# A change to a kernel

A Trainium2 kernel in raw Bass. Each change is traced through the code before it is run; then its result is given, and at the end why.

## The inputs

From the reference program:

~~~python
kernel_name = 'mk_perceiver_d2_seqx_r2_9aad09'
~~~

The reference program's inputs, by name, type and shape:

~~~text
x: float32 [16, 64, 512]
ctx_512: float32 [16, 1601, 256]
L0_xattn_Wq: float32 [512, 512]
L0_xattn_bq: float32 [512]
L0_xattn_Wk: float32 [256, 512]
L0_xattn_bk: float32 [512]
L0_xattn_Wv: float32 [256, 512]
L0_xattn_bv: float32 [512]
L0_xattn_Wo: float32 [512, 512]
L0_xattn_bo: float32 [512]
L0_attn_W_logA: float32 [16, 1, 32]
L0_attn_b_logA: float32 [16, 1]
L0_attn_W_XBC: float32 [16, 160, 32]
L0_attn_b_XBC: float32 [16, 160]
L0_attn_W_gate: float32 [16, 32, 32]
L0_attn_b_gate: float32 [16, 32]
L0_attn_W_out: float32 [512, 512]
L0_attn_b_out: float32 [512]
L0_ffn_router_w: float32 [16, 512]
L0_ffn_router_b: float32 [16]
L0_ffn_w1: float32 [2048, 512]
L0_ffn_b1: float32 [2048]
L0_ffn_w2: float32 [512, 2048]
L0_ffn_b2: float32 [512]
L1_xattn_Wq: float32 [512, 512]
L1_xattn_bq: float32 [512]
L1_xattn_Wk: float32 [256, 512]
L1_xattn_bk: float32 [512]
L1_xattn_Wv: float32 [256, 512]
L1_xattn_bv: float32 [512]
L1_attn_Wq: float32 [512, 64]
L1_attn_Wk: float32 [512, 64]
L1_attn_Wv: float32 [512, 512]
L1_ffn_w_gate: float32 [1536, 512]
L1_ffn_w_up: float32 [1536, 512]
L1_ffn_w_down: float32 [512, 1536]
~~~

## The kernel

This version passes the check below. Parts that the changes do not touch are left out, as marked.

~~~python
from contextlib import ExitStack
import numpy as np
import concourse.bass as bass
from concourse import mybir
F32 = mybir.dt.float32
BF16 = mybir.dt.bfloat16
I16 = mybir.dt.int16
U16 = mybir.dt.uint16
ALU = mybir.AluOpType
ACT = mybir.ActivationFunctionType
AX = mybir.AxisListType.X
P = 128
B, L, D = 16, 64, 512
TOK = B * L
NT = TOK // P
# ... lines 16 to 18 left out
H, DH = 16, D // 16
# ... lines 20 to 24 left out
QW = 401
QUARTERS = [(0, QW)] + [(QW + (QW - 1) * c, QW - 1) for c in range(3)]
NKP = 4 * QW
PTILES = [(n, min(P, NKP - n)) for n in range(0, NKP, P)]
# ... lines 29 to 38 left out
QMAX = 32767.0
class Kit:
    def __init__(self, nc, d, out):
# ... lines 42 to 45 left out
        self.picks = nc.dram_tensor("head_picks", (P, H * P), BF16, kind="Internal").ap()
        self.w1 = nc.dram_tensor("ffn_w1_parts", (4, P, 2, KD, 512), BF16, kind="Internal").ap()
        self.w2 = nc.dram_tensor("ffn_w2_parts", (P, 2, NB, D), BF16, kind="Internal").ap()
        self.queries = nc.dram_tensor("q_rows", (B, P // 4, 4 * 2 * KD * L), BF16, kind="Internal").ap()
        self.scratch = {n: nc.dram_tensor(f"parts_{n}", (P, 2, WCOLS), BF16, kind="Internal").ap()
                        for n in Dequant.MATRICES}
    def sb(self, ctx, name, shape, dt=F32):
        return ctx.enter_context(self.nc.sbuf_tensor(name, shape, dt))
    def ps(self, ctx, name, shape, dt=F32):
        return ctx.enter_context(self.nc.psum_tensor(name, shape, dt))
    def sem(self, ctx, name):
        self.used.append(self.nc.alloc_semaphore(name=name))
        return self.used[-1]
# ... lines 59 to 73 left out
class Norm:
    def __init__(self, k, ctx, name, x, ident, banks, xT, loaded=None, xhat=None, split=None, home=None):
        self.split = split
        self.x, self.ident, self.banks, self.xT = x, ident, banks, xT
# ... lines 78 to 99 left out
    def small_on_vector(self, dve):
        before = NT if self.loaded else 0
# ... lines 102 to 112 left out
        dve.reciprocal(r, root).then_inc(self.s_var, 1)
        dve.wait_ge(self.s_var, 2)
        dve.tensor_tensor(u, r, r, ALU.mult).then_inc(self.s_var, 1)
        dve.wait_ge(self.s_var, 3)
        dve.tensor_tensor(u, u, ve, ALU.mult).then_inc(self.s_var, 1)
        dve.wait_ge(self.s_var, 4)
        dve.tensor_scalar(u, u, -0.5, 1.5, ALU.mult, ALU.add).then_inc(self.s_var, 1)
        dve.wait_ge(self.s_var, 5)
        dve.tensor_tensor(self.rstd[:, :, 0], r, u, ALU.mult).then_inc(self.s_var, 1)
        dve.wait_ge(self.s_var, 6)
    def hat_on_vector(self, dve, tiles):
        for t in tiles:
            dve.tensor_scalar(self.xhat[:, t, :], self.x[:, t, :], self.meanvar[:, t, 0:1],
                              self.rstd[:, t, :], ALU.subtract, ALU.mult).then_inc(self.s_hat, 1)
# ... lines 127 to 156 left out
class SharedNorm(Norm):
# ... lines 158 to 190 left out
    def on_vector(self, dve):
        self.small_on_vector(dve)
        dve.scalar_tensor_tensor(self.shift[:], self.meanvar[:, :, 0], -1.0, self.rstd[:, :, 0], ALU.mult,
                                 ALU.mult).then_inc(self.s_shift, 1)
# ... lines 195 to 200 left out
for _kind, _n in (("K", 0), ("K", 1), ("V", 0), ("K", 2), ("V", 1), ("K", 3), ("V", 2), ("V", 3)):
    if _kind == "K":
        PROJ += [("K", _n, m) for m in range(KD)]
    else:
        PROJ += [("V", (min(P * t + P, NKP) - 1) // QW, t) for t in ((0, 1, 2), (3, 4, 5), (6, 7, 8), (9, 10, 11, 12))[_n]]
# ... lines 206 to 211 left out
NPT = len(PTILES)
NKT = NPT * P
# ... lines 214 to 216 left out
def batch_plan(b):
    slots = []
    for p in range(NPAIR if b < B else 4):
        steps = [("proj", n) for n in range(*SLICES[p])] if b < B - 1 else []
        if b == B - 1:
            steps.append(("tile", p - 1) if p else ("bias", 0))
        if 2 <= NPAIR * b + p < NPAIR * B + 2:
# ... lines 224 to 226 left out
        if b == B and p == 3:
# ... lines 228 to 230 left out
PLANS = [batch_plan(b) for b in range(B + 1)]
# ... lines 232 to 234 left out
def ring_events(b, p):
    g = RING_BASE[b] + sum(1 for s in PLANS[b][:p] for e in s if e[0] != "pv")
    groups = 0
    for e in PLANS[b][p]:
        if e[0] == "pv":
            yield e, None, False
        else:
            yield e, g, groups == EXP_AFTER and b < B
# ... lines 243 to 246 left out
def cross0_batches(k, ident, tri, low, qT, wk, wv, bk, catT, bvT, wo):
    nc, d = k.nc, k.d
    with ExitStack() as ctx:
        stage = k.sb(ctx, "x0_stage", [P, 2, KC, QW])
        chi = k.sb(ctx, "x0_ctx_hi", [P, KC, NKP], BF16)
        clo = k.sb(ctx, "x0_ctx_lo", [P, KC, NKP], BF16)
        qp = k.sb(ctx, "x0_q_rows", [P, 2, 4, 2, KD, L], BF16)
        kT = k.sb(ctx, "x0_kT", [P, 2, 2, KD, NKP], BF16)
        v = k.sb(ctx, "x0_v", [P, 2, NPT, H, 2, DH], BF16)
        prob = k.sb(ctx, "x0_prob", [P, 2, NKP])
# ... lines 257 to 263 left out
        ph_of = [a[:, 0:2 * NKT].bitcast(BF16).rearrange("p (u h n) -> p u h n", u=2, h=2) for a in homes]
        sums_of = [a[:, 2 * NKT:2 * NKT + NPAIR * L].rearrange("p (a q) -> p a q", a=NPAIR) for a in homes]
        shares_of = [a[:, 2 * NKT + NPAIR * L:2 * NKT + NPAIR * L + 4 * L] for a in homes]
# ... lines 267 to 270 left out
        home_x = k.x
# ... lines 272 to 284 left out
        picks = pT[:].rearrange("p u h t n -> p (u h t n)")[:, 0:H * P].rearrange("p (h n) -> p h n", h=H)
# ... lines 286 to 296 left out
        s_pick = k.sem(ctx, "q0_picks_set")
        s_kept = k.sem(ctx, "q0_picks_kept")
# ... lines 299 to 306 left out
        spilled = k.sem(ctx, "x0_q_spilled")
# ... lines 308 to 310 left out
        set_ph = k.sem(ctx, "x0_prob_pad_set")
# ... lines 312 to 314 left out
        hi_done = k.sem(ctx, "x0_hi_done")
        ring_free = k.sem(ctx, "x0_ring_free")
        s_done = k.sem(ctx, "x0_scores_done")
        max_done = k.sem(ctx, "x0_max_done")
        exp_done = k.sem(ctx, "x0_exp_done")
        ph_done = k.sem(ctx, "x0_prob_high_done")
        pl_done = k.sem(ctx, "x0_prob_low_done")
        pl_last = k.sem(ctx, "x0_last_prob_low_done")
        th_in = [k.sem(ctx, f"x0_turned_high_in{n}") for n in range(2)]
        tl_in = [k.sem(ctx, f"x0_turned_low_in{n}") for n in range(2)]
        pv_done = k.sem(ctx, "x0_pv_done")
        inv_done = k.sem(ctx, "x0_inv_done")
        sum_done = k.sem(ctx, "x0_sum_done")
# ... lines 328 to 334 stand in the diff
        PAIRS = NPAIR * B
        LAST = PAIRS - NPAIR
# ... lines 337 to 343 stand in the diff
                if b >= B:
                    return
                if ready is not None:
                    sp.wait_ge(clo_done, ready)
                n0, n = QUARTERS[c]
                sp.dma_start(stage[:, c % 2, :, 0:n], ctxT[:, b, :, n0:n0 + n]).then_inc(ctx_in[c % 2], 16)
            def load_queries(b, free):
                if b >= B:
                    return
                if free is not None:
                    sp.wait_ge(s_done, free)
                for r in range(4):
                    sp.dma_start(qp[32 * r:32 * r + 32, b % 2].rearrange("p a h m q -> p (a h m q)"),
                                 k.queries[b]).then_inc(qp_in[b % 2], 16)
            xv = d["x"].rearrange("(t p) n -> p t n", p=P)
            for n in range(2):
                sp.dma_start(x[:, 4 * n:4 * n + 4, :], xv[:, 4 * n:4 * n + 4, :]).then_inc(s_x[n], 16)
            sp.dma_start(wkf, d["L0_xattn_Wk"].rearrange("(j p) n -> p j n", p=P)).then_inc(s_wkv, 16)
            sp.dma_start(wvf, d["L0_xattn_Wv"].rearrange("(j p) n -> p j n", p=P)).then_inc(s_wkv, 16)
            sp.dma_start(bk[:], d["L0_xattn_bk"]).then_inc(s_wkv, 16)
            sp.dma_start(wq, d["L0_xattn_Wq"].rearrange("(j p) n -> p j n", p=P)).then_inc(s_w, 16)
            sp.dma_start(bq, d["L0_xattn_bq"]).then_inc(s_w, 16)
            load_chunk(0, 0, None)
            load_chunk(0, 1, None)
# ... lines 368 to 376 stand in the diff
                             qT[32 * a:32 * a + 32].rearrange("p b h m q -> p b (h m q)")).then_inc(spilled, 16)
            sp.wait_ge(spilled, 64)
            load_queries(0, None)
            load_queries(1, None)
            load_chunk(1, 0, 3)
            load_chunk(1, 1, 4)
# ... lines 383 to 388 stand in the diff
                    u = g % 2
                    sp.wait_ge(ph_done, g + 1)
                    if g >= 2:
                        sp.wait_ge(pv_done, g - 1)
                    ph = ph_of[g >= LAST]
                    sp.dma_start(pT[:, u, 0], ph[:, u, 0], transpose=True).then_inc(th_in[u], 16)
                    if g < PAIRS - 1:
                        sp.wait_ge(pl_done, g + 1)
                    else:
                        sp.wait_ge(pl_last, 1)
                    sp.dma_start(pT[:, u, 1], ph[:, u, 1], transpose=True).then_inc(tl_in[u], 16)
                    if g == LAST - 3:
                        sp.wait_ge(clo_done, 4 * B)
                        sp.dma_start(bo, d["L0_xattn_bo"].partition_broadcast(P)).then_inc(bo_in, 16)
                    if g == LAST + 2:
                        sp.wait_ge(ring_free, OUT + 1)
                        for n in range(2):
# ... lines 406 to 412 stand in the diff
                        load_queries(b + 1, NPAIR * b)
                    if p == 3:
                        load_chunk(b + 2, 1, 4 * b + 8)
                    if p == 6:
                        load_chunk(b + 2, 2, 4 * b + 9)
                    if p == 7:
# ... lines 419 to 425 stand in the diff
            pool.memset(ident[:], 0.0).then_inc(s_const, 1)
            pool.wait_ge(s_const, 1)
            pool.affine_select(out=ident[:], in_=ident[:], compare_op=ALU.not_equal, fill=1.0, base=0,
                               pattern=[[-1, P]], channel_multiplier=1).then_inc(s_ident, 1)
            for c in range(1, 4):
                pad = slice(QW * c + QW - 1, QW * c + QW)
                pool.memset(chi[:, :, pad], 0.0).then_inc(set_done, 1)
                pool.memset(clo[:, :, pad], 0.0).then_inc(set_done, 1)
            pool.memset(zero[:], 0.0).then_inc(set_done, 1)
            pool.wait_ge(set_done, 7)
            def high_part(b, c, ready):
                n = QUARTERS[c][1]
                pool.wait_ge(ctx_in[c % 2], 16 * (2 * b + (c // 2 + 1)))
                pool.wait_ge(ring_full, ready)
                pool.tensor_tensor(chi[:, :, QW * c:QW * c + n], stage[:, c % 2, :, 0:n],
                                   zero[:].unsqueeze(2).broadcast_to([P, KC, n]), ALU.add).then_inc(chi_done, 1)
            def low_part(b, c):
                n = QUARTERS[c][1]
                at = slice(QW * c, QW * c + n)
                pool.wait_ge(chi_done, 4 * b + c + 1)
                pool.tensor_tensor(clo[:, :, at], stage[:, c % 2, :, 0:n], chi[:, :, at],
# ... lines 447 to 452 stand in the diff
                pool.affine_select(out=picks, in_=picks, compare_op=ALU.not_equal, fill=1.0, base=-32 * n,
                                   pattern=[[-1, H], [0, P]], channel_multiplier=1).then_inc(s_pick, 1)
            pool.memset(tri[:], 1.0).then_inc(s_const, 1)
            pool.memset(low[:], 0.0).then_inc(s_const, 1)
            pool.wait_ge(s_const, 3)
            pool.affine_select(out=tri[:], in_=tri[:], compare_op=ALU.is_ge, fill=0.0, base=0,
                               pattern=[[1, P]], channel_multiplier=-1).then_inc(s_const, 1)
            pool.wait_ge(s_const, 4)
            pool.affine_select(out=tri[:, L:P], in_=tri[:, L:P], compare_op=ALU.is_ge, fill=0.0, base=-L,
                               pattern=[[0, P - L]], channel_multiplier=1).then_inc(s_const, 1)
            pool.affine_select(out=low[:], in_=low[:], compare_op=ALU.is_ge, fill=FAR, base=0,
                               pattern=[[-1, P]], channel_multiplier=1).then_inc(s_const, 1)
# ... lines 465 to 474 stand in the diff
            splits = {0: [("high", 1, 2)], 1: [("low", 1, 2)], 2: [("high", 1, 3)], 3: [("low", 1, 3)],
                      5: [("high", 2, 0)], 6: [("low", 2, 0)], 7: [("high", 2, 1), ("low", 2, 1)]}
            for b in range(B):
                for p in range(NPAIR):
                    g = NPAIR * b + p
                    for part, ahead, c in splits.get(p, ()):
                        if b + ahead < B:
                            if part == "high":
                                high_part(b + ahead, c, ring_number(b + ahead - 1, LAST_USE[c]) + 1)
                            else:
                                low_part(b + ahead, c)
                    if g == PAIRS - 1:
# ... lines 487 to 490 left out
                    ph = ph_of[g >= LAST]
                    pool.tensor_tensor(ph[:, g % 2, 1, 0:NKP], prob[:, g % 2, :], ph[:, g % 2, 0, 0:NKP],
                                       ALU.subtract).then_inc(pl_done, 1)
        @block.tensor
        def _(pe):
# ... lines 496 to 548 left out
            def bias_row(g):
# ... lines 550 to 552 left out
                for i in range(4):
                    last_i = pe.matmul(ring[g % RING][:], bvT[:, i:i + 1].broadcast_to([P, P]), wo[:, i, :],
# ... lines 555 to 563 left out
            def folded(b, g):
# ... lines 565 to 569 left out
                for r in range(2):
                    pe.matmul(ring[g % RING][L * r:L * r + L, 0:4 * L], fold[:].rearrange("p h d -> p (h d)"),
                              sums_of[b == B - 1][:, r::2, :], start=True, stop=True)
                for n in range(4):
                    for r in range(2):
                        for h in range(2):
                            pair = (NPAIR * b + 2 * n + r) % NINV
                            rows = slice(L * r + DH * h, L * r + DH * h + DH)
                            last = pe.matmul(ring[g % RING][rows, 4 * L + L * n:4 * L + L * n + L],
                                             rinv[:, pair:pair + 1].broadcast_to([P, DH]), ident[:, L * h:L * h + L],
# ... lines 580 to 597 left out
            for b, plan in enumerate(PLANS):
                for p in range(len(plan)):
                    if b < B:
                        scores_of(b, p)
                    for e, g, _ in ring_events(b, p):
# ... lines 603 to 609 left out
                        elif e[0] == "out":
                            if e[1] == B - 1:
                                k.keep_busy(pe, ident, score[:, 0:512], 8)
                            folded(e[1], g)
                            if e[1] == B - 1:
# ... lines 615 to 620 left out
        def _(act):
# ... lines 622 to 639 left out
            def high(g):
# ... lines 641 to 643 left out
                elif g == 0:
                    act.wait_ge(set_ph, 4)
                nc.scalar.copy(ph_of[g >= LAST][:, g % 2, 0, 0:NKP], prob[:, g % 2, :]).then_inc(ph_done, 1)
# ... lines 647 to 650 left out
            for b, plan in enumerate(PLANS):
                for p in range(len(plan)):
                    pair = NPAIR * b + p
                    todo = [exps, high] if b < B else []
                    seen = 0
                    for e, g, vector in ring_events(b, p):
# ... lines 657 to 662 left out
                        if e[0] == "out" and b == B - 1:
# ... lines 664 to 666 left out
                        if e[0] == "out":
                            act.wait_ge(hi_done, g)
                            act.wait_ge(ring_full, g + 1)
                            nc.scalar.copy(shares_of[e[1] == B - 1], ring[g % RING][:, 4 * L:8 * L]).then_inc(hi_done, 1)
# ... lines 671 to 678 left out
        def _(dve):
# ... lines 680 to 696 left out
                dve.wait_ge(hi_done, g + 1)
                if kind == "K":
                    n0, w = QW * c, QUARTERS[c][1]
                    dve.scalar_tensor_tensor(
                        kT[:, par, 1, m, n0:n0 + w], ring[g % RING][:, 0:w],
                        bk[:, KD * turned(c) + m:KD * turned(c) + m + 1],
                        kT[:, par, 0, m, n0:n0 + w], ALU.add, ALU.subtract).then_inc(ring_free, 1)
                else:
                    kw = PTILES[m][1]
                    dve.tensor_tensor(v[0:kw, par, m, :, 1, :],
                                      ring[g % RING][0:kw, :].rearrange("p (h d) -> p h d", h=H),
                                      v[0:kw, par, m, :, 0, :], ALU.subtract).then_inc(ring_free, 1)
            def inverse(g):
# ... lines 710 to 716 stand in the diff
                                  ALU.add).then_inc(x_done, 1)
                if t < NT - 1:
                    k.tile_stats(dve, home_x, t, (x_done, t + 1))
                else:
                    dve.wait_ge(x_done, NT)
            def summed(g):
                dve.wait_ge(pv_done, g + 1)
                dve.tensor_reduce(sums_of[g >= LAST][:, g % NPAIR, :], pv[:, 0:2 * L].rearrange("p (s q) -> p q s", s=2), AX,
                                  ALU.add).then_inc(sum_done, 1)
            def low_of_last():
                u = (PAIRS - 1) % 2
                dve.wait_ge(ph_done, PAIRS)
                dve.wait_ge(tl_in[u], 16 * (PAIRS // 2 - 1))
                ph = ph_of[1]
                dve.tensor_tensor(ph[:, u, 1, 0:NKP], prob[:, u, :], ph[:, u, 0, 0:NKP],
                                  ALU.subtract).then_inc(pl_last, 1)
            half = ident[:].rearrange("p (h s d) -> p h s d", h=2, s=2)
            norm.on_vector(dve)
            dve.wait_ge(s_ident, 1)
            dve.tensor_tensor(fold[:], half[:, :, 0, :], half[:, :, 1, :], ALU.add).then_inc(fold_set, 1)
# ... lines 737 to 744 left out
            for n, (m, c) in enumerate(qgroups):
                dve.wait_ge(s_q, n + 1)
                dve.tensor_scalar(qf[:, n % 2, :], quarter[2 + n % 2], bq[:, m:m + 1], float(DH) ** -0.5,
                                  ALU.add, ALU.mult).then_inc(s_qf, 1)
# ... lines 749 to 756 left out
            for c in range(1, 4):
                dve.memset(score[:, 512 * c + QW - 1:512 * c + QW], FAR).then_inc(set_pad, 1)
            dve.wait_ge(set_pad, 3)
            for n in range(NPROJ):
                project_lo(n, 0, n)
            for b, plan in enumerate(PLANS):
                for p in range(len(plan)):
                    pair = NPAIR * b + p
                    if b < B:
                        dve.wait_ge(s_done, pair + 1)
                        dve.tensor_reduce(nmax[:, pair % 2:pair % 2 + 1], scores, mybir.AxisListType.XY, ALU.max,
                                          negate=True).then_inc(max_done, 1)
                    if 3 <= pair < PAIRS + 3:
# ... lines 770 to 777 stand in the diff
                            if vector:
                                project_hi(e[1], 1 - b % 2, g)
                            project_lo(e[1], 1 - b % 2, g)
                        elif e[0] == "out":
                            dve.wait_ge(hi_done, g + 1)
                            dve.tensor_tensor(catT[:, :, L * e[1]:L * e[1] + L],
                                              ring[g % RING][:, 0:4 * L].rearrange("p (n q) -> p n q", n=4),
                                              shares_of[e[1] == B - 1].rearrange("p (n q) -> p n q", n=4), ALU.mult).then_inc(ring_free, 1)
                        elif e[0] in ("tile", "bias"):
                            t = e[1]
                            if e[0] == "bias":
                                dve.wait_ge(bo_in, 16)
                            elif t == 0:
                                dve.wait_ge(ring_free, BIAS + 1)
                            dve.wait_ge(ring_full, g + 1)
                            to, to_add = (kept[t], bo) if t < NT - 1 else (home_x[:, t, :], home_x[:, t, :])
                            if e[0] == "bias":
                                to, to_add = bo, bo
                            for n, done in ((0, hi_done), (D // 2, ring_free)):
                                w = slice(n, n + D // 2)
                                dve.tensor_tensor(to[:, w], ring[g % RING][:, w], to_add[:, w], ALU.add).then_inc(done, 1)
# ... lines 799 to 806 stand in the diff
NS = 64
XA = P + 4
SETS = (6, 0, 2)
def state_space(k, ident, tri, x):
    nc, d = k.nc, k.d
    with ExitStack() as ctx:
        xT = k.sb(ctx, "m_xT", [P, KD, TOK])
        wB = k.sb(ctx, "m_wB", [P, KD, NS])
        wC = k.sb(ctx, "m_wC", [P, KD, NS])
        wXA = k.sb(ctx, "m_wXA", [P, KD, XA])
        wG = k.sb(ctx, "m_wG", [P, KD, P])
        wO = k.sb(ctx, "m_wO", [P, KD, D])
        bB = k.sb(ctx, "m_bB", [P, 2, NPAIR])
# ... lines 820 to 843 left out
        banks = [two[n // 2][:, 512 * (n % 2):512 * (n % 2) + 512] for n in range(8)]
# ... lines 845 to 886 left out
        def _(pool):
# ... lines 888 to 891 left out
            for i in range(16):
# ... lines 893 to 896 left out
                pool.tensor_tensor(fw_parts[:, u, 0], fw[:, u], zero[:].broadcast_to([P, 1024]), ALU.add).then_inc(s_fhi, 1)
# ... lines 898 to 900 left out
        def _(sp):
# ... lines 902 to 911 left out
            sp.dma_start(sel3[:].rearrange("p h n -> p (h n)"), k.picks).then_inc(s_sel3, 16)
# ... lines 913 to 942 left out
        def _(pe):
# ... lines 944 to 965 left out
            for n, (w, g, c) in enumerate(steps):
# ... lines 967 to 971 left out
                for a in range(4):
                    r, half = slice(32 * a, 32 * a + 32), NS * ((a + c) % 2)
                    last = pe.matmul(banks[SETS[n % 3] + a // 2][half:half + NS, :], (wB, wC)[w][r, g, :],
# ... lines 975 to 1003 left out
            for n, (t, g) in enumerate(units):
# ... lines 1005 to 1016 left out
                for a in range(4):
                    half = NS * ((a + t // 4) % 2)
                    r = slice(half, half + NS)
# ... lines 1020 to 1058 left out
        def _(dve):
# ... lines 1060 to 1074 left out
            dve.tensor_scalar(barred[:], tri[:].unsqueeze(1).broadcast_to([P, 4, P]), -BARRED, BARRED,
                              ALU.mult, ALU.add).then_inc(s_bar, 1)
            dve.wait_ge(s_c, 1)
            for n in range(2):
# ... lines 1079 to 1089 left out
                dve.tensor_scalar(minus3[part_rows, c], cum3[part_rows, c], -1.0, None, ALU.mult).then_inc(s_cumT, 1)
# ... lines 1091 to 1095 left out
            def gated(n):
                t, g = units[n]
                dve.wait_ge(s_y, n + 1)
                dve.tensor_tensor(yg[:, g, t * P:(t + 1) * P], banks[6 + n % 2][:, 0:P],
                                  gT[:, g, t * P:(t + 1) * P], ALU.mult).then_inc(s_yg, 1)
            def mixed(n):
# ... lines 1102 to 1105 left out
                for r in range(2):
                    last = dve.tensor_tensor(mix[:, n % 2, r::2, :], dec[:, n % 2, r::2, :],
                                             banks[2 + 2 * (n % 2) + r][:, 0:2 * P].rearrange("p (a i) -> p a i", a=2),
                                             ALU.mult)
# ... lines 1110 to 1128 left out
def block_ffn(k, ident, x, wqk, bqk):
    nc, d = k.nc, k.d
    with ExitStack() as ctx:
# ... lines 1132 to 1158 left out
        banks = [k.ps(ctx, f"f_bank{n}", [P, 512]) for n in range(8)]
# ... lines 1160 to 1185 left out
        AHEAD = 4
        hidden_banks = [banks[n] for n in (3, 4, 5, 7, 2, 6)]
        @block.sync
        def _(sp):
# ... lines 1190 to 1193 left out
            sp.dma_start(sel[:].rearrange("p h n -> p (h n)"), k.picks[0:NB]).then_inc(s_in, 16)
# ... lines 1195 to 1222 left out
        def _(pe):
# ... lines 1224 to 1260 left out
            for n in range(AHEAD - 1):
                hidden(n)
            turned_masks(0)
            hidden(AHEAD - 1)
            pe.wait_ge(s_mtc, 1)
            for n in range(AHEAD):
                masks(n)
            for n in range(AHEAD, len(groups)):
# ... lines 1269 to 1330 left out
        def _(dve):
# ... lines 1332 to 1335 left out
            dve.tensor_reduce(order[:, 0, :], lower[:], AX, ALU.add).then_inc(s_order, 1)
            def tiles(c):
                return slice(4 * c, 4 * c + 4)
            def wide(a):
                return a.unsqueeze(2).broadcast_to([P, 4, NB])
            def softmax(c):
                dve.wait_ge(s_r, c + 1)
                z, p, s = logit[:, tiles(c), :], prob[:, tiles(c), :], stat[:, :, tiles(c)]
                dve.tensor_tensor(z, banks[2 + 4 * c][:, 0:4 * NB].rearrange("p (t n) -> p t n", t=4),
                                  rb[:].unsqueeze(1).broadcast_to([P, 4, NB]), ALU.add).then_inc(s_v[c], 1)
                dve.wait_ge(s_v[c], 1)
                dve.tensor_reduce(s[:, 0], z, AX, ALU.max).then_inc(s_v[c], 1)
# ... lines 1348 to 1350 left out
                dve.tensor_reduce(s[:, 1], p, AX, ALU.add).then_inc(s_v[c], 1)
                dve.wait_ge(s_v[c], 4)
                dve.reciprocal(s[:, 2], s[:, 1]).then_inc(s_v[c], 1)
                dve.wait_ge(s_v[c], 5)
                dve.tensor_tensor(p, p, wide(s[:, 2]), ALU.mult).then_inc(s_v[c], 1)
            def compared(c):
                p = prob[:, tiles(c), :]
                dve.wait_ge(s_v[c], 6)
                dve.tensor_tensor(beats[:, 0], p.unsqueeze(2).broadcast_to([P, 4, NB, NB]),
                                  p.unsqueeze(3).broadcast_to([P, 4, NB, NB]), ALU.is_ge).then_inc(s_v[c], 1)
            def below(c):
                dve.wait_ge(s_v[c], 7)
                dve.tensor_tensor(beats[:, 1], beats[:, 0], lower[:].unsqueeze(1).broadcast_to([P, 4, NB, NB]),
                                  ALU.mult).then_inc(s_v[c], 1)
            def beaten(c):
                dve.wait_ge(s_v[c], 8)
                dve.tensor_reduce(rank[:, 0, tiles(c), :], beats[:, 1], AX, ALU.add).then_inc(s_v[c], 1)
            def beating(c):
                dve.wait_ge(s_v[c], 8)
                dve.tensor_reduce(rank[:, 1, tiles(c), :], beats[:, 1].rearrange("p t i j -> p t j i"), AX,
                                  ALU.add).then_inc(s_v[c], 1)
            def masked_of(c):
# ... lines 1373 to 1377 left out
                dve.scalar_tensor_tensor(mask[:, tiles(c), :], rank[:, 2, tiles(c), :], float(NB - 1 - TOPK),
                                         order[:].broadcast_to([P, 4, NB]), ALU.add, ALU.is_lt).then_inc(s_v[c], 1)
            def turned_mask(c):
                dve.wait_ge(s_mtt, c + 1)
                dve.tensor_scalar(maskT[:, 512 * c:512 * c + 512], banks[c][0:NB, :], -1.0, OFF,
                                  ALU.add, ALU.mult).then_inc(s_mtc, 1)
# ... lines 1384 to 1431 left out
        banks = [k.ps(ctx, f"yq_bank{n}", [P, 512]) for n in range(8)]
# ... lines 1433 to 1495 left out
def cross1_batches(k, ident, x, qk, cq, cT, cT_in, cn, cn_in):
    nc, d = k.nc, k.d
    with ExitStack() as ctx:
# ... lines 1499 to 1644 left out
        def _(dve):
            def tile(u, par, scores, products):
                if scores:
                    dve.wait_ge(s_s, u + 1)
                    dve.tensor_reduce(stat[:, par, 0:1], score[:, 0:NK], AX, ALU.max).then_inc(s_m, 1)
# ... lines 1650 to 1657 left out
                if products:
                    other = 1 - par
                    dve.wait_ge(s_e, u)
                    dve.reciprocal(rinv[:], stat[:, other, 3:4]).then_inc(s_inv, 1)
                    dve.wait_ge(s_inv, u)
                    dve.wait_ge(s_pv, u)
                    dve.tensor_scalar(o[:], pv[:, 0:CD], rinv[:], None, ALU.mult).then_inc(s_o, 1)
# ... lines 1665 to 1673 left out
def self1(k, ident, low, x, wug, wd, w_in):
    nc, d = k.nc, k.d
    with ExitStack() as ctx:
# ... lines 1677 to 1685 left out
        banks = [k.ps(ctx, f"s_bank{n}", [P, 512]) for n in range(8)]
# ... lines 1687 to 1792 left out
        def _(dve):
# ... lines 1794 to 1798 left out
            for c in range(2):
                part = slice(HALF * c, HALF * c + HALF)
                dve.wait_ge(s_s, c + 1)
                dve.tensor_tensor(sc[:, part, :], banks[4 + c][:].rearrange("p (t n) -> p t n", t=HALF),
                                  low[:].unsqueeze(1).broadcast_to([P, HALF, P]), ALU.add).then_inc(s_sc, 1)
                dve.wait_ge(s_sc, c + 1)
                dve.tensor_reduce(stat[:, 0, part], sc[:, part, :], AX, ALU.max).then_inc(s_m, 1)
                dve.wait_ge(s_m, c + 1)
                dve.tensor_scalar(stat[:, 1, part], stat[:, 0, part], -float(DQ) ** -0.5, None, ALU.mult).then_inc(s_b, 1)
# ... lines 1808 to 1812 left out
            dve.reciprocal(stat[:, 3, :], stat[:, 2, :]).then_inc(s_r, 1)
            dve.wait_ge(s_r, 1)
            for t in range(NT):
                dve.wait_ge(s_o, t + 1)
                dve.scalar_tensor_tensor(x[:, t, :], banks[2 + t % 2][:], stat[:, 3, t:t + 1], x[:, t, :],
                                         ALU.mult, ALU.add).then_inc(s_x, 1)
                k.tile_stats(dve, x, t, (s_x, t + 1))
NF = 1536
MF = NF // P
QB = 32
WCOLS = NF * D // P
class Dequant:
# ... lines 1825 to 1827 left out
    FIRST = 5
    def __init__(self, k, ctx, stage):
# ... lines 1830 to 1837 left out
        self.s_unit = k.sem(ctx, "w_units")
# ... lines 1839 to 1844 left out
        for n, name in enumerate(self.MATRICES):
            src = k.d[name].rearrange("(o p) c -> p o c", p=P)
            for a in range(MF):
                j, og = (a // (MF // 4), a % (MF // 4)) if n < 2 else (a, 0)
# ... lines 1849 to 1851 left out
    def front_at(self, i):
        if i < self.EARLY:
            return self.FIRST + 27 * i // self.EARLY
# ... lines 1855 to 1892 left out
    def front_on_vector(self, dve, i):
# ... lines 1894 to 1899 left out
        dve.tensor_reduce(s, blocks, AX, ALU.max, apply_absolute_value=True).then_inc(self.s_unit, 1)
        dve.wait_ge(self.s_unit, 6 * i + 1)
        dve.tensor_scalar(s, s, 1.0 / 7.0, 1e-12, ALU.mult, ALU.max).then_inc(self.s_unit, 1)
        dve.wait_ge(self.s_unit, 6 * i + 2)
        dve.reciprocal(inv, s).then_inc(self.s_unit, 1)
        dve.wait_ge(self.s_unit, 6 * i + 3)
        dve.tensor_tensor(blocks, blocks, inv.unsqueeze(2).broadcast_to([P, 512 // QB, QB]),
                          ALU.mult).then_inc(self.s_unit, 1)
# ... lines 1908 to 1911 left out
    def multiply_on_gpsimd(self, pool, i):
        blocks = self.w[:, i % self.SLOTS, :].rearrange("p (b n) -> p b n", n=QB)
        pool.wait_ge(self.s_unit, 6 * i + 6)
        pool.tensor_tensor(blocks, blocks, self.scale[:, i % self.SLOTS, 0].unsqueeze(2).broadcast_to([P, 512 // QB, QB]),
                           ALU.mult).then_inc(self.s_back, 1)
# ... lines 1917 to 1925 left out
def quant_ffn(k, ident, x, wug, wd, s_w):
    nc, d = k.nc, k.d
    with ExitStack() as ctx:
        up = k.sb(ctx, "g_up", [P, MF, TOK])
        gate = k.sb(ctx, "g_gate", [P, MF, TOK])
# ... lines 1931 to 1934 left out
        osplit = wug[:].rearrange("p a b n -> p (a b n)").rearrange("p (h m n) -> p h m n", h=2, m=MF)
        NB_T = 4
        tmp = wug[:, 1].rearrange("p h n -> p (h n)").bitcast(F32)[:, 0:NB_T * TOK].rearrange("p (a n) -> p a n", a=NB_T)
        whole = [a[:].rearrange("p m n -> p (m n)").bitcast(I16).rearrange("p (m n s) -> p m n s", m=MF, s=2)[:, :, :, 0]
                 for a in (up, gate)]
        fraction = tmp.rearrange("p a n -> p (a n)").bitcast(U16).rearrange("p (a n s) -> p a n s", a=NB_T, s=2)[:, :, :, 0]
        amax = k.sb(ctx, "g_amax", [P, 5, 2 * MF])
        peak = k.sb(ctx, "g_peak", [P, 5, 2])
        unit = k.sb(ctx, "g_unit", [P, 5, 4])
        big = k.sb(ctx, "g_round", [P, 1])
        shift = k.sb(ctx, "g_shift", [P, NT])
        banks = [k.ps(ctx, f"g_bank{n}", [P, 512]) for n in range(8)]
# ... lines 1947 to 1949 left out
        s_spread = k.sem(ctx, "g_peak_spread")
        s_peak = k.sem(ctx, "g_peak")
        s_all = k.sem(ctx, "g_peak_all")
        s_unit = k.sem(ctx, "g_unit")
# ... lines 1954 to 1963 left out
        s_am2 = k.sem(ctx, "g_product_absmax")
        s_h1 = k.sem(ctx, "g_silu_rounded")
        s_h2 = k.sem(ctx, "g_hidden_out")
        s_am3 = k.sem(ctx, "g_out_absmax")
        s_o1 = k.sem(ctx, "g_out_rounded")
        s_oh = k.sem(ctx, "g_out_high")
        s_ol = k.sem(ctx, "g_out_low")
        s_y = k.sem(ctx, "g_y_full")
        s_x = k.sem(ctx, "g_x_done")
        s_st = k.sem(ctx, "g_stored")
        norm = Norm(k, ctx, "g", x, ident, banks, None, xhat=xhat)
        block = ctx.enter_context(nc.Block())
        groups = [(1, m + a, c) for m in range(0, MF, 2) for c in range(2) for a in range(2)]
# ... lines 1977 to 1985 stand in the diff
            out = k.out.rearrange("(t p) n -> p t n", p=P)
            for t in range(NT):
                sp.wait_ge(s_x, t + 1)
                sp.dma_start(out[:, t, :], x[:, t, :]).then_inc(s_st, 16)
            sp.wait_ge(s_st, 16 * NT)
        @block.gpsimd
        def _(pool):
            pool.memset(big[:], ROUND).then_inc(s_big, 1)
            pool.wait_ge(s_peak, 1)
            pool.partition_all_reduce(peak[:, 0, 1:2], peak[:, 0, 0:1], P, bass.bass_isa.ReduceOp.max).then_inc(s_all, 1)
        @block.tensor
# ... lines 1997 to 2003 stand in the diff
                norm.turn_on_tensor(pe, t, (norm.s_hat, t + 1) if t < NT // 2 else (s_hat2, t - NT // 2 + 1))
            pe.wait_ge(norm.s_xT, 1)
            k.keep_busy(pe, ident, banks[0], 18)
            for n, (w, m, c) in enumerate(groups):
                if n in (0, 2):
                    pe.wait_ge(s_xl, NT // 2 if n == 0 else NT)
                if n in (0, half):
                    pe.wait_ge(s_w[w], 16)
                if n >= NB_G:
                    pe.wait_ge(s_am, n - NB_G + 1)
                wt = wug[:, w].rearrange("p h (j n) -> p h j n", j=KD)
                for i, (hw, hx) in enumerate(TERMS):
                    for j in range(KD):
                        last = pe.matmul(banks[2 + n % NB_G][:], wt[:, hw, j, m * P:(m + 1) * P],
                                         xs[:, hx, j, 512 * c:512 * c + 512],
                                         start=(i == 0 and j == 0), stop=(i == 2 and j == KD - 1))
# ... lines 2020 to 2027 stand in the diff
            pe.wait_ge(s_unit, 13)
            pe.wait_ge(s_w[2], 16)
            for n, (m, at) in enumerate(HALVES):
                pe.wait_ge(s_ol, n + 1)
                for t in range(at.start // P, at.stop // P):
                    for i, (hh, hw) in enumerate(TERMS):
                        last = pe.matmul(banks[t][:], osplit[:, hh, m, t * P:(t + 1) * P], wd[:, hw, m, :],
                                         start=(m == 0 and i == 0), stop=(m == MF - 1 and i == 2))
                    if m == MF - 1:
                        last.then_inc(s_y, 1)
        @block.scalar
        def _(act):
# ... lines 2040 to 2047 left out
            for t in range(NT):
                act.wait_ge(norm.s_turned, t + 1)
                nc.scalar.activation(uT[:, :, t * P:(t + 1) * P], banks[t][:].rearrange("p (j n) -> p j n", j=KD),
                                     ACT.Identity, bias=big[:], scale=unit[:, 0, 1:2]).then_inc(norm.s_xT, 1)
            def hidden(n):
                w, m, c = groups[n]
                act.wait_ge(s_ug, n + 1)
                nc.scalar.mul((up, gate)[w][:, m, 512 * c:512 * c + 512], banks[2 + n % NB_G][:],
                              unit[:, 0, 0:1]).then_inc(s_ugc, 1)
            def rounded(dst, src, n, done):
                nc.scalar.activation(dst, src, ACT.Identity, bias=big[:], scale=unit[:, n, 1:2]).then_inc(done, 1)
            def chain(c):
                if c < MF:
# ... lines 2061 to 2063 left out
                if 1 <= c <= MF:
# ... lines 2065 to 2068 left out
                    nc.scalar.activation(tmp[:, i % NB_T, :], whole[1][:, i, :], ACT.Sigmoid,
                                         scale=unit[:, 1, 0:1]).then_inc(s_sg, 1)
# ... lines 2071 to 2074 left out
            for n in range(half):
                hidden(n)
            for m in range(MF):
                hidden(half + 2 * m)
                hidden(half + 2 * m + 1)
                for c in STEPS[m]:
                    chain(c)
            for m in range(AHEAD):
                silu(m)
            act.wait_ge(s_unit, 10)
            for m in range(MF):
                rounded(up[:, m, :], up[:, m, :], 3, s_u1)
                if 1 <= m and AHEAD + m - 1 < MF:
                    silu(AHEAD + m - 1)
            act.wait_ge(s_unit, 15)
            for m, at in HALVES:
                rounded(gate[:, m, at], gate[:, m, at], 4, s_o1)
        @block.vector
        def _(dve):
            def peak_of(n, a):
# ... lines 2095 to 2101 stand in the diff
                dve.wait_ge(s_unit, count)
                dve.reciprocal(unit[:, n, 1:2], unit[:, n, 0:1]).then_inc(s_unit, 1)
            norm.small_on_vector(dve)
            dve.scalar_tensor_tensor(shift[:], norm.meanvar[:, :, 0], -1.0, norm.rstd[:, :, 0], ALU.mult,
                                     ALU.mult).then_inc(s_shift, 1)
            norm.hat_on_vector(dve, range(NT // 2))
            dve.wait_ge(norm.s_hat, NT // 2)
            for n, done in ((0, norm.s_hat), (1, s_hat2)):
                dve.wait_ge(done, NT // 2)
                part = slice(NT // 2 * n, NT // 2 * n + NT // 2)
                dve.tensor_reduce(amax[:, 0, part], xhat[:, part, :], AX, ALU.max,
                                  apply_absolute_value=True).then_inc(s_am2, 1)
            dve.wait_ge(s_am2, 2)
            peak_of(0, amax[:, 0, 0:NT])
            dve.wait_ge(s_all, 1)
# ... lines 2117 to 2124 left out
            def absmax(n):
                w, m, c = groups[n]
                dve.wait_ge(s_ugc, n + 1)
                dve.tensor_reduce(amax[:, 3 - 2 * w, 2 * m + c:2 * m + c + 1], (up, gate)[w][:, m, 512 * c:512 * c + 512],
                                  AX, ALU.max, apply_absolute_value=True).then_inc(s_am, 1)
            for n in range(half):
                absmax(n)
            dve.wait_ge(s_am, half)
            peak_of(1, amax[:, 1, :])
            absmax(half)
            whole_peak(1)
            unit_of(1, 3)
            def chain(c):
                if 2 <= c <= MF + 1:
                    i = c - 2
                    dve.wait_ge(s_sg, i + 1)
                    dve.tensor_scalar(tmp[:, i % NB_T, :], tmp[:, i % NB_T, :], 65535.0 / 65536.0, ROUND / 65536.0,
                                      ALU.min, ALU.add).then_inc(s_s2, 1)
                    dve.wait_ge(s_s2, i + 1)
                    dve.tensor_tensor(gate[:, i, :], fraction[:, i % NB_T, :], whole[1][:, i, :],
                                      ALU.mult).then_inc(s_gs, 1)
                if c >= 3:
                    i = c - 3
                    dve.wait_ge(s_gs, i + 1)
                    dve.tensor_reduce(amax[:, 2, i:i + 1], gate[:, i, :], AX, ALU.max,
                                      apply_absolute_value=True).then_inc(s_am2, 1)
            for m in range(MF):
# ... lines 2152 to 2176 stand in the diff
            dve.tensor_tensor(unit[:, 3, 2:3], unit[:, 2, 0:1], unit[:, 3, 0:1], ALU.mult).then_inc(s_unit, 1)
            dve.wait_ge(s_unit, 11)
            dve.tensor_scalar(unit[:, 3, 3:4], unit[:, 3, 2:3], 1.0 / QMAX, None, ALU.mult).then_inc(s_unit, 1)
            def out_peak(m):
                dve.tensor_reduce(amax[:, 4, m:m + 1], gate[:, m, :], AX, ALU.max,
                                  apply_absolute_value=True).then_inc(s_am3, 1)
            for m in range(MF):
                dve.wait_ge(s_h1, m + 1)
                dve.wait_ge(s_u1, m + 1)
                dve.tensor_tensor(gate[:, m, :], whole[1][:, m, :], whole[0][:, m, :], ALU.mult).then_inc(s_h2, 1)
                dve.wait_ge(s_h2, m + 1)
                out_peak(m)
            dve.wait_ge(s_am3, MF)
            peak_of(4, amax[:, 4, 0:MF])
            whole_peak(4)
            dve.wait_ge(s_unit, 12)
            dve.tensor_scalar(unit[:, 4, 0:1], peak[:, 4, 1:2], unit[:, 3, 3:4], 1e-12, ALU.mult,
                              ALU.max).then_inc(s_unit, 1)
            dve.wait_ge(s_unit, 13)
            dve.reciprocal(unit[:, 4, 2:3], unit[:, 4, 0:1]).then_inc(s_unit, 1)
            dve.wait_ge(s_unit, 14)
            dve.tensor_tensor(unit[:, 4, 1:2], unit[:, 4, 2:3], unit[:, 3, 2:3], ALU.mult).then_inc(s_unit, 1)
# ... lines 2199 to 2204 left out
            for t in range(NT):
                dve.wait_ge(s_y, t + 1)
                dve.scalar_tensor_tensor(x[:, t, :], banks[t][:], unit[:, 4, 0:1], x[:, t, :], ALU.mult,
                                         ALU.add).then_inc(s_x, 1)
def cross0(k, ident, tri, low, x):
    d = k.d
    with ExitStack() as c0:
        catT = k.sb(c0, "catT", [P, 4, TOK])
        bvT = k.sb(c0, "bvT", [P, 4])
        qT = x[:].rearrange("p t n -> p (t n)").bitcast(BF16).rearrange("p (b h m q) -> p b h m q", b=B, h=2, m=KD)
# ... lines 2215 to 2219 left out
def build(nc, d, out):
    k = Kit(nc, d, out)
    with ExitStack() as ctx:
# ... lines 2223 to 2237 left out
        wd = k.sb(ctx, "g_wd", [P, 2, MF, D], BF16)
# ... lines 2239 to 2268 left out
    ctx = i["ctx_512"]
# ... lines 2270 to 2302 left out
def kernel(**inputs):
# ... lines 2304 to 2312 left out
    return r.results[0]["out"].reshape(B, L, D)
~~~

## The check

Each version is built for the chip and then run in the instruction-level simulator with its race detector on. The run must end, and the outputs must be finite and agree with the reference within bounds. A version can fail by a data race, a semaphore race, a deadlock, NaN or inf, wrong values, a read of memory that it has not written, or a refusal by the build. The simulator fills memory that was never written with NaN and refuses most reads of bytes that still belong to an earlier tile.

## Change 1, to the kernel above

~~~diff
--- before.py
+++ after.py
@@ -328,7 +328,7 @@
         fold_set = k.sem(ctx, "x0_fold_set")
         wo_in = k.sem(ctx, "x0_wo_in")
         bo_in = k.sem(ctx, "o0_bo_in")
-        x_in = k.sem(ctx, "o0_x_in")
+        x_in = [k.sem(ctx, f"o0_x_in{n}") for n in range(2)]
         x_done = k.sem(ctx, "o0_x_done")
         block = ctx.enter_context(nc.Block())
         ctxT = d["ctxT"].rearrange("b (j p) n -> p b j n", p=P)
@@ -337,7 +337,8 @@
         OUTS = [next(g for e, g, _ in ring_events(b + 1, 2) if e[0] == "out") for b in range(B)]
         OUT = OUTS[B - 2]
         BIAS = next(g for e, g, _ in ring_events(B - 1, 0) if e[0] == "bias")
-        X_BEHIND = {2: (0,), 3: (1, 2), 4: (3,), 5: (4, 5), 6: (6, 7)}
+        X_BEHIND = {2: (0,), 3: (1, 2), 4: (3,), 5: (4, 5), 7: (6, 7)}
+        X_EARLY = 6
         @block.sync
         def _(sp):
             def load_chunk(b, c, ready):
@@ -368,9 +369,6 @@
             sp.dma_start(bvT[:], d["L0_xattn_bv"]).then_inc(bv_in, 16)
             load_chunk(0, 2, 1)
             load_chunk(0, 3, 2)
-            sp.wait_ge(s_pick, 4)
-            sp.dma_start(k.picks, picks.rearrange("p h n -> p (h n)")).then_inc(s_kept, 16)
-            sp.wait_ge(s_kept, 16)
             sp.wait_ge(s_qlo, len(qgroups))
             for a in range(4):
                 sp.dma_start(k.queries[:, :, 512 * a:512 * a + 512].rearrange("b p n -> p b n"),
@@ -383,6 +381,9 @@
             load_chunk(1, 2, 5)
             load_chunk(1, 3, 6)
             sp.dma_start(wo[:], d["L0_xattn_Wo"].rearrange("t p n -> p t n")).then_inc(wo_in, 16)
+            sp.wait_ge(s_pick, 4)
+            sp.dma_start(k.picks, picks.rearrange("p h n -> p (h n)")).then_inc(s_kept, 16)
+            sp.wait_ge(s_kept, 16)
             for b in range(B):
                 for p in range(NPAIR):
                     g = NPAIR * b + p
@@ -406,7 +407,7 @@
                             sp.wait_ge(th_in[n], 16 * (LAST // 2))
                             sp.wait_ge(tl_in[n], 16 * (LAST // 2))
                     for t in X_BEHIND.get(g - LAST, ()):
-                        sp.dma_start(home_x[:, t, :], xv[:, t, :]).then_inc(x_in, 16)
+                        sp.dma_start(home_x[:, t, :], xv[:, t, :]).then_inc(x_in[t >= X_EARLY], 16)
                     if p == 1:
                         load_chunk(b + 2, 0, 4 * b + 7)
                     if p == 2 and b:
@@ -419,7 +420,8 @@
                         load_chunk(b + 2, 3, 4 * b + 10)
             sp.wait_ge(wo_in, 16)
             sp.wait_ge(bo_in, 16)
-            sp.wait_ge(x_in, 16 * NT)
+            sp.wait_ge(x_in[0], 16 * X_EARLY)
+            sp.wait_ge(x_in[1], 16 * (NT - X_EARLY))
             sp.wait_ge(bv_in, 16)
         @block.gpsimd
         def _(pool):
@@ -447,6 +449,10 @@
                                    ALU.subtract).then_inc(clo_done, 1)
             for c in range(4):
                 low_part(0, c)
+            pool.wait_ge(spilled, 64)
+            for u in range(2):
+                for h in range(2):
+                    pool.memset(ph_of[0][:, u, h, NKP:NKT], 0.0).then_inc(set_ph, 1)
             pool.memset(picks, 0.0).then_inc(s_pick, 1)
             for n in range(3):
                 pool.wait_ge(s_pick, n + 1)
@@ -465,10 +471,6 @@
             pool.wait_ge(s_const, 6)
             pool.affine_select(out=low[:, 0:L], in_=low[:, 0:L], compare_op=ALU.is_ge, fill=FAR, base=L - 1,
                                pattern=[[0, L]], channel_multiplier=-1).then_inc(s_const, 1)
-            pool.wait_ge(spilled, 64)
-            for u in range(2):
-                for h in range(2):
-                    pool.memset(ph_of[0][:, u, h, NKP:NKT], 0.0).then_inc(set_ph, 1)
             for c in range(2):
                 high_part(1, c, ring_number(0, LAST_USE[c]) + 1)
                 low_part(1, c)
@@ -710,7 +712,7 @@
                 dve.wait_ge(exp_done, g + 1)
                 dve.reciprocal(rinv[:, g % NINV:g % NINV + 1], rsum[:, g % NINV:g % NINV + 1]).then_inc(inv_done, 1)
             def residual(t):
-                dve.wait_ge(x_in, 16 * NT)
+                dve.wait_ge(x_in[t >= X_EARLY], 16 * (X_EARLY if t < X_EARLY else NT - X_EARLY))
                 if t < NT - 1:
                     dve.wait_ge(ring_free, next(g for e, g, _ in ring_events(B - 1, t + 1) if e[0] == "tile") + 1)
                 dve.tensor_tensor(home_x[:, t, :], home_x[:, t, :], kept[t] if t < NT - 1 else bo,
@@ -770,8 +772,8 @@
                         summed(pair - 3)
                     if b == B and p == 0:
                         low_of_last()
-                    if b == B and p < 2:
-                        for t in ((0, 1, 2, 3), (4, 5))[p]:
+                    if b == B and p < 3:
+                        for t in ((0, 1, 2), (3,), (4,))[p]:
                             residual(t)
                     for e, g, vector in ring_events(b, p):
                         if e[0] == "proj":
@@ -799,8 +801,8 @@
                     if b < B:
                         inverse(pair)
                     if b == B and p == 2:
-                        residual(NT - 2)
-                        residual(NT - 1)
+                        for t in range(5, NT):
+                            residual(t)
             k.tile_stats(dve, home_x, NT - 1, (ring_free, RING_BASE[B + 1]))
 def load_x_again(k, sp, x, s_in):
     sp.dma_start(x[:], k.d["x"].rearrange("(t p) n -> p t n", p=P)).then_inc(s_in, 16)
@@ -1977,9 +1979,8 @@
         groups += [(0, m, c) for m in range(MF) for c in range(2)]
         half = len(groups) // 2
         NB_G = 6
-        FIRST = MF - 1
-        AHEAD = 3
-        STEPS = [range((MF + 3) * m // FIRST, (MF + 3) * (m + 1) // FIRST) if m < FIRST else () for m in range(MF)]
+        AHEAD = 1
+        STEPS = [range((MF + 3) * m // MF, (MF + 3) * (m + 1) // MF) for m in range(MF)]
         HALVES = [(0, slice(0, 512)), (0, slice(512, TOK))] + [(m, slice(0, TOK)) for m in range(1, MF)]
         @block.sync
         def _(sp):
@@ -1997,7 +1998,7 @@
         def _(pe):
             def spread(n):
                 pe.wait_ge(s_peak, n + 1)
-                pe.transpose(banks[0][:, P * (n - 1):P * n], peak[:, n, 0:1].broadcast_to([P, P]),
+                pe.transpose(banks[n % 2][:, P * (n - 1):P * n], peak[:, n, 0:1].broadcast_to([P, P]),
                              ident[:]).then_inc(s_spread, 1)
             k.keep_busy(pe, ident, banks[7], 15)
             for t in range(NT):
@@ -2020,8 +2021,7 @@
                 last.then_inc(s_ug, 1)
                 if n == half:
                     spread(1)
-                if n == half + 2 * FIRST:
-                    spread(2)
+            spread(2)
             spread(3)
             spread(4)
             k.keep_busy(pe, ident, banks[1], 12)
@@ -2095,7 +2095,7 @@
                 dve.tensor_reduce(peak[:, n, 0:1], a, AX, ALU.max).then_inc(s_peak, 1)
             def whole_peak(n):
                 dve.wait_ge(s_spread, n)
-                dve.tensor_reduce(peak[:, n, 1:2], banks[0][:, P * (n - 1):P * n], AX, ALU.max).then_inc(s_all, 1)
+                dve.tensor_reduce(peak[:, n, 1:2], banks[n % 2][:, P * (n - 1):P * n], AX, ALU.max).then_inc(s_all, 1)
                 dve.wait_ge(s_all, n + 1)
             def unit_of(n, count):
                 dve.tensor_scalar(unit[:, n, 0:1], peak[:, n, 1:2], 1.0 / QMAX, 1e-12, ALU.mult, ALU.max).then_inc(s_unit, 1)
@@ -2152,25 +2152,23 @@
                 for n in (half + 2 * m, half + 2 * m + 1):
                     if n > half:
                         absmax(n)
-                    if n == half + 2 * FIRST:
-                        whole_peak(2)
-                        dve.wait_ge(s_unit, 4)
-                        dve.tensor_scalar(unit[:, 2, 2:3], peak[:, 2, 1:2], unit[:, 1, 0:1], 2.0 ** -16 / QMAX,
-                                          ALU.mult, ALU.mult).then_inc(s_unit, 1)
-                        dve.wait_ge(s_unit, 5)
-                        dve.tensor_scalar(unit[:, 2, 0:1], unit[:, 2, 2:3], 1e-12, None, ALU.max).then_inc(s_unit, 1)
-                        dve.wait_ge(s_unit, 6)
-                        dve.reciprocal(unit[:, 2, 3:4], unit[:, 2, 0:1]).then_inc(s_unit, 1)
-                        dve.wait_ge(s_unit, 7)
-                        dve.tensor_scalar(unit[:, 2, 1:2], unit[:, 2, 3:4], unit[:, 1, 0:1], 2.0 ** -16,
-                                          ALU.mult, ALU.mult).then_inc(s_unit, 1)
                 for c in STEPS[m]:
                     chain(c)
-                if m == FIRST - 1:
-                    dve.wait_ge(s_am2, 2 + MF)
-                    peak_of(2, amax[:, 2, 0:MF])
+            dve.wait_ge(s_am2, 2 + MF)
+            peak_of(2, amax[:, 2, 0:MF])
             dve.wait_ge(s_am, len(groups))
             peak_of(3, amax[:, 3, :])
+            whole_peak(2)
+            dve.wait_ge(s_unit, 4)
+            dve.tensor_scalar(unit[:, 2, 2:3], peak[:, 2, 1:2], unit[:, 1, 0:1], 2.0 ** -16 / QMAX,
+                              ALU.mult, ALU.mult).then_inc(s_unit, 1)
+            dve.wait_ge(s_unit, 5)
+            dve.tensor_scalar(unit[:, 2, 0:1], unit[:, 2, 2:3], 1e-12, None, ALU.max).then_inc(s_unit, 1)
+            dve.wait_ge(s_unit, 6)
+            dve.reciprocal(unit[:, 2, 3:4], unit[:, 2, 0:1]).then_inc(s_unit, 1)
+            dve.wait_ge(s_unit, 7)
+            dve.tensor_scalar(unit[:, 2, 1:2], unit[:, 2, 3:4], unit[:, 1, 0:1], 2.0 ** -16,
+                              ALU.mult, ALU.mult).then_inc(s_unit, 1)
             whole_peak(3)
             unit_of(3, 9)
             dve.wait_ge(s_unit, 10)
~~~

### Trace

1. Hunks in order.
- a. `x_in` becomes two semaphores.
- b. `X_BEHIND` key 6 becomes 7; `X_EARLY = 6`.
- c, d. The spill of `picks` (waits on `s_pick`, `s_kept`) moves behind the `wo` load on SP.
- e. The `home_x` loads increment `x_in[t >= X_EARLY]`.
- f. The final SP waits are split in two.
- g, h. The Pool wait on `spilled` and the four `ph_of[0]` pad memsets move ahead of the `picks` setup.
- i. `residual` waits on one of the two semaphores.
- j, k. `residual` calls are spread as (0,1,2), (3), (4), then 5..7.
- l. `FIRST` goes; `AHEAD = 1`; new `STEPS`.
- m, o. `spread` and `whole_peak` use `banks[n % 2]`.
- n. `spread(2)` moves after the PE loop.
- p. `peak_of(2)`, `whole_peak(2)` and the unit 2 chain move after the DVE loop.

2. `x_in` counts. NT = 8; NPAIR = 8 (p reaches 7, 16 heads in pairs); PAIRS = 128, LAST = 120. Keys 2..5 load tiles 0..5: six DMAs, 96 = 16·6. Key 7 is g = 127, the last trip, and loads tiles 6 and 7: 32 = 16·(8−6). A bool indexes a list as 0 or 1. Can a partial count meet a wait? Every wait asks for the full total of its semaphore, so it cannot. The Trainium skill, "DMA: Bandwidth & Descriptors", warns that shared semaphores mislead at intermediate counts; none is used here.

3. Later load of tiles 6 and 7. It stays behind the guards at `g == LAST + 2` and behind more SP waits than before. At g = 127 it follows `sp.wait_ge(pl_last, 1)`. `pl_last` comes from `low_of_last()`, which DVE runs at b = B, p = 0 just before the first `residual`. Tiles 0..2 wait on `x_in[0]`, whose DMAs were issued by g = 125. Tiles 6 and 7 are first waited for at p = 2, after `low_of_last`. No cycle forms.

4. Residual order. p = 0: 0,1,2; p = 1: 3; p = 2: 4 before the ring events, 5,6,7 after them. The order stays 0..7, so `(x_done, t + 1)` and `wait_ge(x_done, NT)` still match. PLANS[B] has 4 slots, so p = 2 exists. Tile 7 also has a "tile" event reading `home_x[:, 7]`. `residual(7)` sits where it sat, after the p = 2 events, and its `x_in[1]` wait still precedes the first read there. The lines giving that event's slot are left out. The `ring_free` waits refer to batch B−1 events, already issued.

5. SP/Pool cycle? Pool now waits on `spilled` ≥ 64 before producing `s_pick`. In the old SP order `s_pick` came before the spill, which would now deadlock, but hunk c removes it. SP reaches the spill after `load_chunk(0, 3, 2)` (`clo_done` ≥ 2) and `s_qlo`. The four `low_part(0, c)` precede the Pool wait. `ident` is set at the top of Pool. In the old order `tri` and `low` came before the `spilled` wait; they are outputs for later phases, and no printed line of the query path reads them. This closes.

6. New SP position of `wait_ge(s_pick, 4)`. It follows `load_chunk(1, 2, 5)` and `load_chunk(1, 3, 6)`, which need `clo_done` 5 and 6 from `low_part(1, 0)` and `low_part(1, 1)`. Pool emits all four `s_pick` increments before those, and they depend only on `spilled`. `high_part(1, c)` needs `ring_full` from the batch 0 projections. These ran ahead of the SP loop in the old order too, since those chunk loads already preceded it. `picks` aliases `pT`; the first transpose into `pT[:, 0, 0]` is in the loop after `sp.wait_ge(s_kept, 16)`, which closes the overwrite. The pad memsets remain behind `spilled` and are consumed through `act.wait_ge(set_ph, 4)`.

7. `STEPS` with MF = 12: bounds 15·m//12 = 0,1,2,3,5,6,7,8,10,11,12,13,15. All c in 0..14 are covered. c = 14 gives i = 11, so `s_am2` reaches 2 + 12 before `wait_ge(s_am2, 2 + MF)`. ACT and DVE use the same `STEPS[m]` after the same groups. DVE `chain(c)` needs sigmoid c−2, which ACT issues in `chain(c−1)`, earlier than ACT's own step c. The pattern is only stretched, and PE's `s_am` wait six groups back is still met.

8. `s_peak`, `s_spread`, `s_all`. DVE increments `s_peak` for n = 0,1,2,3,4 in that order, so `spread(n)`'s wait n+1 matches. `spread(2)` follows all matmuls and waits for 3. That needs ACT chain 12 and DVE chain 14, neither of which needs a later PE instruction. `whole_peak(2)` waits on `s_spread` 2 and `s_all` 3, then `whole_peak(3)` waits on 3 and 4. These are consistent.

9. PSUM banks. The Trainium skill, "PSUM — Partial Sum Buffer", says two engines in one bank and quadrant collide even at disjoint columns. Now `peak_of(3)` precedes `whole_peak(2)`, so `spread(3)` can write while DVE reads spread 2's result. Spread 2 is in bank 0, columns 128..256; spread 3 is in bank 1, columns 256..384. Different banks, so no collision.
- `spread(4)` writes bank 0, columns 384..512, after `s_peak` ≥ 5. `peak_of(4)` follows `whole_peak(2)`'s completion wait `s_all` ≥ 3.
- `spread(1)` writes bank 1, columns 0..128. ACT last read bank 1 for `uT` at t = 1. PE's first matmuls wait on `s_xl`, and `s_peak` ≥ 2 descends from ACT `hidden` outputs issued after those reads, on a FIFO queue.
- The hidden groups use banks 2..7 only.
- `spread(3)` in bank 1 follows `whole_peak(1)`'s `s_all` ≥ 2 wait through `peak_of(3)`.

10. `keep_busy(pe, ident, banks[1], 12)` after `spread(4)`. Does it hit `whole_peak(3)`'s read of bank 1? `spread(4)` waits on `s_peak` ≥ 5, produced after `dve.wait_ge(s_all, 4)`, so that read has completed. `whole_peak(4)` reads bank 0 while the filler writes bank 1: disjoint. The output matmuls into bank 0 wait on `s_unit` ≥ 13, produced after `whole_peak(4)`.

11. `s_unit` counts. Unit 0 gives 1, 2; `unit_of(1, 3)` gives 3, 4; the moved chain gives 5..8; `unit_of(3, 9)` gives 9, 10. The sequence is unchanged. `unit_of(3, 9)` increments without a wait on `s_unit` 8 itself. Both come from one FIFO engine with `whole_peak(3)` between them, as before.

12. `AHEAD = 1`. ACT runs silu(0), waits on `s_unit` 10, then for m = 1..11 runs silu(m) after `rounded(m)`. All 12 run once, in order, so `s_h1` and `s_u1` both reach m+1 for DVE. The body of `silu` is left out. By its position it needs unit 2, which DVE produces at count 8 without any later ACT work, since all `hidden` and `chain` calls precede it. Count 10 needs only `spread(3)`.

13. Weighing. No cycle, count mismatch or unordered access was found on the printed lines. The riskiest new access is `spread(3)` overlapping `whole_peak(2)`, closed by `banks[n % 2]`. Next is the bank 1 filler, closed by `pe.wait_ge(s_peak, n + 1)` in `spread(4)`. The remaining doubt lies in omitted lines: `silu` and the timing of tile 7's ring event. The version is expected to pass.

Verdict before the run: it passes the check (chance of passing: 77 in 100).

### Result

The version passed the check. It also gave the right result on a Trainium2 chip.

## Why change 1 passed

A near version failed with a data race:

~~~text
PsumBankConflict: PSUM bank conflict (core 0): DVE READ(g_bank0) and the earlier PE WRITE(g_bank0) both use PSUM bank 0, partitions 0-31, and nothing orders them: the earlier instruction is PE instruction #12433 and engine DVE is only synchronized with PE instructions through #12432.
Prior Instruction I-22433 :  PE Matmult wait:S[g_peak]>=4 out=[dt.float32@g_bank0_set+256:[[512, 128], [1, 128]]] in=[dt.float32@ident_set:[[128, 128], [1, 128]], dt.float32@g_peak_set+6:[[10, 128], [0, 128]]] start_tensor_calc=True stop_tensor_calc=True is_transpose=True tile_size=(128, 128) tile_position=(0, 0)  update:S[g_peak_spread]++1
[cut]
~~~

From that version to this one:

~~~diff
--- before.py
+++ after.py
@@ -1999,5 +1999,5 @@
             def spread(n):
                 pe.wait_ge(s_peak, n + 1)
-                pe.transpose(banks[0][:, P * (n - 1):P * n], peak[:, n, 0:1].broadcast_to([P, P]),
+                pe.transpose(banks[n % 2][:, P * (n - 1):P * n], peak[:, n, 0:1].broadcast_to([P, P]),
                              ident[:]).then_inc(s_spread, 1)
             k.keep_busy(pe, ident, banks[7], 15)
@@ -2096,5 +2096,5 @@
             def whole_peak(n):
                 dve.wait_ge(s_spread, n)
-                dve.tensor_reduce(peak[:, n, 1:2], banks[0][:, P * (n - 1):P * n], AX, ALU.max).then_inc(s_all, 1)
+                dve.tensor_reduce(peak[:, n, 1:2], banks[n % 2][:, P * (n - 1):P * n], AX, ALU.max).then_inc(s_all, 1)
                 dve.wait_ge(s_all, n + 1)
             def unit_of(n, count):
~~~

The tight spot is the new VectorE order `peak_of(2, ...)`, `peak_of(3, ...)`, `whole_peak(2)`. `peak_of(3, ...)` raises `s_peak` to 4, which releases `spread(3)` on TensorE, while `whole_peak(2)` waits only for `dve.wait_ge(s_spread, n)` with n = 2. Nothing orders that transpose against that read. In the kernel before the change both used `banks[0]` safely, because `whole_peak(2)` and its `dve.wait_ge(s_all, n + 1)` came ahead of `peak_of(3, ...)`.

The rule comes from the Trainium skill, "PSUM — Partial Sum Buffer": two engines in one bank and quadrant at once collide, even on disjoint columns. `banks[n % 2]` keeps it right: spread 2 goes to bank 0, columns 128 to 256, and spread 3 to bank 1, columns 256 to 384.

The near version kept `banks[0]` in both lines. Its message names a transpose waiting on `S[g_peak]>=4` and writing `g_bank0_set+256`, which is `spread(3)`. The message names a VectorE read of `g_bank0`, and its instruction line is cut. VectorE is synchronized only through #12432, one short of the write at #12433. That matches `whole_peak(2)`, whose wait covers `spread(2)` and not `spread(3)`. No chip run of the near version is shown; the skill page has colliding reads returning wrong data and status 1004.

Reuse stays ordered: `spread(4)` and the bank 1 `keep_busy` sit behind `s_peak` 5, raised after both earlier reads completed.

The trace in hindsight. The forecast was right. Step 9 decided it: it named `spread(3)` overlapping `whole_peak(2)` and closed it by the bank split, the pair the near version's message points to. Step 10 closed the bank 1 filler. Counts in steps 2, 7, 8 and 11 recount correctly. 

Several steps rested on left-out lines: 4 (slot of the tile 7 event), 5 (readers of `tri` and `low` in the query path), 6 (projections behind `ring_full`), 7 (ScalarE `chain` waits), 11 (unit 0 counts) and 12 (`silu`). The pass settles the two doubts of step 13, `silu` with `AHEAD = 1` and tile 7, for this build.

To carry over. When a raw Bass change moves a signal that releases a TensorE write ahead of a VectorE read of PSUM, list the bank of each and check that they differ or that a wait orders them; disjoint columns of one bank are not enough.
